# Attention core rescheduled: one-bank score units in three-slot PSUM rings, per-key-tile probability buffers, causal zeroing on GpSimd after the exponential, and later early-weight loads

A Trainium2 kernel in raw Bass, reviewed for correctness before it was run.

## The reference

~~~python
import numpy as np
import jax
import jax.numpy as jnp
def _softmax(x, axis=-1):
    return jax.nn.softmax(x, axis=axis)
def _gelu(x):
    return jax.nn.gelu(x, approximate=True)
def _silu(x):
    return jax.nn.silu(x)
def _sigmoid(x):
    return jax.nn.sigmoid(x)
def _layernorm(x, axis=-1, eps=1e-05):
    m = jnp.mean(x, axis=axis, keepdims=True)
    v = jnp.var(x, axis=axis, keepdims=True)
    return (x - m) / jnp.sqrt(v + eps)
def _scatter_add(tgt, idx, src, axis=0):
    return tgt.at[idx].add(src)
def _segment_sum(src, seg, n):
    return jax.ops.segment_sum(src, seg, n)
kernel_name = 'mk_seq_postln_d1_jaxref_r4_2e2900'
def setup_inputs(seed: int=0):
    np.random.seed(seed)
    _w = jnp.asarray
    def _L0_attn_setup():
        import jax, jax.numpy as jnp
        import numpy as np
        D_MODEL = 256
        N_HEADS = 16
        D_K = D_MODEL // N_HEADS
        D_V = D_MODEL // N_HEADS
        key = jax.random.key(seed)
        ks = jax.random.split(key, 9)
        B, S = (4, 512)
        s = 1.0 / np.sqrt(D_MODEL)
        return {'x': jax.random.normal(ks[0], (B, S, D_MODEL), dtype=jnp.float32), 'w_q': jax.random.uniform(ks[1], (D_MODEL, N_HEADS * D_K), jnp.float32, -s, s), 'b_q': jax.random.uniform(ks[2], (N_HEADS * D_K,), jnp.float32, -s, s), 'w_k': jax.random.uniform(ks[3], (D_MODEL, N_HEADS * D_K), jnp.float32, -s, s), 'b_k': jax.random.uniform(ks[4], (N_HEADS * D_K,), jnp.float32, -s, s), 'w_v': jax.random.uniform(ks[5], (D_MODEL, N_HEADS * D_V), jnp.float32, -s, s), 'b_v': jax.random.uniform(ks[6], (N_HEADS * D_V,), jnp.float32, -s, s), 'w_o': jax.random.uniform(ks[7], (N_HEADS * D_V, D_MODEL), jnp.float32, -s, s), 'b_o': jax.random.uniform(ks[8], (D_MODEL,), jnp.float32, -s, s)}
    _L0_attn_in = _L0_attn_setup()
    def _L0_ffn_setup():
        import jax, jax.numpy as jnp
        import numpy as np
        B, T, C, I, E = (4, 512, 256, 704, 7)
        def _swiglu(h, w1, w2, w3):
            return jax.nn.silu(h @ w1.T) * (h @ w3.T) @ w2.T
        key = jax.random.key(seed)
        ks = jax.random.split(key, 9)
        sc_c = 1.0 / np.sqrt(C)
        sc_i = 1.0 / np.sqrt(I)
        return {'x': jax.random.normal(ks[0], (B, T, C), jnp.float32), 'router_w': jax.random.normal(ks[1], (E, C), jnp.float32) * sc_c, 'routing_bias': jnp.zeros((E,), jnp.float32), 'sw1': jax.random.normal(ks[2], (I, C), jnp.float32) * sc_c, 'sw2': jax.random.normal(ks[3], (C, I), jnp.float32) * sc_i, 'sw3': jax.random.normal(ks[4], (I, C), jnp.float32) * sc_c, 'ew1': jax.random.normal(ks[5], (E, I, C), jnp.float32) * sc_c, 'ew2': jax.random.normal(ks[6], (E, C, I), jnp.float32) * sc_i, 'ew3': jax.random.normal(ks[7], (E, I, C), jnp.float32) * sc_c}
    _L0_ffn_in = _L0_ffn_setup()
    _d = {'L0_attn_x': _L0_attn_in['x'], 'L0_attn_w_q': _L0_attn_in['w_q'], 'L0_attn_b_q': _L0_attn_in['b_q'], 'L0_attn_w_k': _L0_attn_in['w_k'], 'L0_attn_b_k': _L0_attn_in['b_k'], 'L0_attn_w_v': _L0_attn_in['w_v'], 'L0_attn_b_v': _L0_attn_in['b_v'], 'L0_attn_w_o': _L0_attn_in['w_o'], 'L0_attn_b_o': _L0_attn_in['b_o'], 'L0_ffn_router_w': _L0_ffn_in['router_w'], 'L0_ffn_routing_bias': _L0_ffn_in['routing_bias'], 'L0_ffn_sw1': _L0_ffn_in['sw1'], 'L0_ffn_sw2': _L0_ffn_in['sw2'], 'L0_ffn_sw3': _L0_ffn_in['sw3'], 'L0_ffn_ew1': _L0_ffn_in['ew1'], 'L0_ffn_ew2': _L0_ffn_in['ew2'], 'L0_ffn_ew3': _L0_ffn_in['ew3']}
    _x0 = _d['L0_attn_x']
    _d['L0_attn_x'] = jax.random.normal(jax.random.fold_in(jax.random.key(seed), 1), (8, 512, 256), dtype=_x0.dtype)
    del _x0
    return _d
def reference(L0_attn_x, L0_attn_w_q, L0_attn_b_q, L0_attn_w_k, L0_attn_b_k, L0_attn_w_v, L0_attn_b_v, L0_attn_w_o, L0_attn_b_o, L0_ffn_router_w, L0_ffn_routing_bias, L0_ffn_sw1, L0_ffn_sw2, L0_ffn_sw3, L0_ffn_ew1, L0_ffn_ew2, L0_ffn_ew3):
    def _L0_attn_ref(x, w_q, b_q, w_k, b_k, w_v, b_v, w_o, b_o):
        import jax, jax.numpy as jnp
        import numpy as np
        D_MODEL = 256
        N_HEADS = 16
        D_K = D_MODEL // N_HEADS
        D_V = D_MODEL // N_HEADS
        B, S, _ = x.shape
        def split_heads(t, d):
            return t.reshape(B, S, N_HEADS, d).transpose(0, 2, 1, 3)
        q = split_heads(x @ w_q + b_q, D_K)
        k = split_heads(x @ w_k + b_k, D_K)
        v = split_heads(x @ w_v + b_v, D_V)
        scale = 1.0 / jnp.sqrt(jnp.asarray(D_K, x.dtype))
        scores = jnp.einsum('bhsd,bhtd->bhst', q, k) * scale
        causal = jnp.triu(jnp.ones((S, S), dtype=bool), k=1)
        scores = jnp.where(causal, -jnp.inf, scores)
        attn = jax.nn.softmax(scores, axis=-1)
        out = jnp.einsum('bhst,bhtd->bhsd', attn, v)
        out = out.transpose(0, 2, 1, 3).reshape(B, S, N_HEADS * D_V)
        return out @ w_o + b_o
    def _L0_ffn_ref(x, router_w, routing_bias, sw1, sw2, sw3, ew1, ew2, ew3):
        import jax, jax.numpy as jnp
        import numpy as np
        B, T, C, I, E = (4, 512, 256, 704, 7)
        def _swiglu(h, w1, w2, w3):
            return jax.nn.silu(h @ w1.T) * (h @ w3.T) @ w2.T
        b, t, c = x.shape
        shared_out = _swiglu(x, sw1, sw2, sw3)
        logits = jnp.clip(x @ router_w.T + routing_bias, -50.0, 50.0)
        probs = jax.nn.sigmoid(logits)
        num_switched = 1
        topk_probs, topk_idx = jax.lax.top_k(probs, num_switched)
        topk_probs = jnp.clip(topk_probs, 1e-08, 1.0 - 1e-08)
        xf = x.reshape(-1, c)
        sel = topk_idx.reshape(-1)
        p = topk_probs.reshape(-1)
        switched = jnp.zeros_like(xf)
        n_experts = ew1.shape[0]
        for e in range(n_experts):
            y = _swiglu(xf, ew1[e], ew2[e], ew3[e])
            w = jnp.where(sel == e, p, 0.0)
            switched = switched + w[:, None] * y
        switched = switched.reshape(b, t, c)
        total_weight = 0.5 + topk_probs.sum(axis=-1)
        total_weight = jnp.clip(total_weight[..., None] + 1e-08, 0.5, 2.0)
        return 0.5 / total_weight * shared_out + switched / total_weight
    x = L0_attn_x
    x = _layernorm(x + _L0_attn_ref(x, L0_attn_w_q, L0_attn_b_q, L0_attn_w_k, L0_attn_b_k, L0_attn_w_v, L0_attn_b_v, L0_attn_w_o, L0_attn_b_o), axis=-1)
    x = _layernorm(x + _L0_ffn_ref(x, L0_ffn_router_w, L0_ffn_routing_bias, L0_ffn_sw1, L0_ffn_sw2, L0_ffn_sw3, L0_ffn_ew1, L0_ffn_ew2, L0_ffn_ew3), axis=-1)
    return x
_drawn_inputs = setup_inputs
def setup_inputs(seed=0):
    import zlib
    import numpy as np
    out = dict(_drawn_inputs(seed))
    spreads = {'L0_ffn_routing_bias': (0.0, 0.1)}
    factors = {'L0_attn_b_q': 5.827, 'L0_attn_b_k': 8.0}
    for name, (base, spread) in spreads.items():
        noise = np.random.default_rng([zlib.crc32(name.encode()), seed]).standard_normal(out[name].shape)
        drawn = base * np.exp(spread * noise) if base else spread * noise
        out[name] = jnp.asarray(drawn.astype(out[name].dtype))
    for name, factor in factors.items():
        out[name] = (out[name] * factor).astype(out[name].dtype)
    return out
~~~

## The kernel before

This version passed the check below.

Parts that the change does not touch are left out, as marked.

~~~python
from contextlib import ExitStack
import concourse.bass as bass
from concourse import mybir
ALU = mybir.AluOpType
ACT = mybir.ActivationFunctionType
AX_X = mybir.AxisListType.X
F32 = mybir.dt.float32
BF16 = mybir.dt.bfloat16
I32 = mybir.dt.int32
U32 = mybir.dt.uint32
P = 128
B, S, D = 8, 512, 256
H, DH = 16, 16
TOK = B * S
TT = TOK // P
NT = S // P
KD = D // P
QH = 4
NQ = H // QH
QUADS = B * NQ
I, E = 704, 7
NW = E + 1
UP = 2 * I
KI = -(-I // P)
LAST = I - (KI - 1) * P
UPW, DNW = KD * UP, KI * D
SLOT = UPW + DNW
PIECE = I // 2
RT = TT + E
SORTED = RT * P
SCALE = 0.25
EPS = 1e-5
MASKED = -1e30
K_PARTS = (0, 0, 1, 1, 0, 2)
Q_PARTS = (0, 1, 0, 1, 2, 0)
NP_ = len(K_PARTS)
SR = NP_ * DH
SM = SR + 3
def wait(eng, sem, count):
    if not isinstance(count, int) or count > 0:
        eng.wait_ge(sem, count)
def block_kernel(nc, x, w_qkv, b_qk, b_v, w_o, b_o, w_r, b_r, w_sets, out):
    with ExitStack() as ctx:
        def sb(name, shape, dt=F32):
            return ctx.enter_context(nc.sbuf_tensor(name, shape, dt))
        def sem(name):
            return ctx.enter_context(nc.semaphore(name))
        qk_parts = nc.dram_tensor("qk_parts", [2, 3, QUADS * QH * DH, S], BF16, kind="Internal").ap()
        rows_in = nc.dram_tensor("rows_in", [TOK + SORTED, D], F32, kind="Internal").ap()
        rows_out = nc.dram_tensor("rows_out", [TOK + SORTED, D], F32, kind="Internal").ap()
        weights = sb("weights", [P, NW * SLOT])
        res = sb("res", [P, TT, D])
        work = sb("work", [P, 6144])
        EARLY = 4
        place = [EARLY * SLOT]
        def carve(words):
            at = place[0]
            place[0] += words
            assert place[0] <= NW * SLOT
            return weights[:, at:at + words]
        v_all = carve(B * NT * D).rearrange("p (b n c) -> p b n c", b=B, n=NT)
        shared_at = place[0]
        x_in = [carve(NT * D).rearrange("p (n c) -> p n c", n=NT) for _ in range(2)]
        xT = [carve(KD * S).rearrange("p (k n) -> p k n", k=KD) for _ in range(2)]
        qk32 = [carve(S) for _ in range(2)]
# ... lines 66 to 68 left out
        place[0] = shared_at
        q_st = [carve(QH * S // 2).bitcast(BF16).rearrange("p (h n) -> p h n", h=QH) for _ in range(NQ)]
        k_st = [carve(QH * S // 2).bitcast(BF16).rearrange("p (h n) -> p h n", h=QH) for _ in range(NQ)]
        place[0] = EARLY * SLOT
        RING = 4
        att_in = [carve(D) for _ in range(RING)]
        attT = [carve(D).rearrange("p (k n) -> p k n", k=KD) for _ in range(RING)]
        x_res = [carve(D) for _ in range(RING)]
        xb = [carve(D) for _ in range(RING)]
        hid = [carve(D) for _ in range(RING)]
        x1 = [carve(D) for _ in range(RING)]
        x1T = [carve(D).rearrange("p (k n) -> p k n", k=KD) for _ in range(RING)]
        y_own = weights[:, 0:TT * D].rearrange("p (t c) -> p t c", t=TT)
        probs = work[:, 0:4096].rearrange("p (j h n) -> p j h n", j=2, h=QH)
        o_sb = work[:, 4096:4608]
        v_ext = [work[:, 4608 + 512 * i:5120 + 512 * i].rearrange("p (n h d) -> p n h d", n=NT, h=QH) for i in range(2)]
        f_x = [work[:, 256 * i:256 * (i + 1)] for i in range(2)]
        f_xT = [work[:, 512 + 256 * i:768 + 256 * i].rearrange("p (k n) -> p k n", k=KD) for i in range(2)]
        f_s = work[:, 1024:1024 + I]
        f_h = [work[:, 1728 + I * i:1728 + I * (i + 1)] for i in range(2)]
        f_hT = [work[:, 3136 + KI * P * i:3136 + KI * P * (i + 1)].rearrange("p (k n) -> p k n", k=KI) for i in range(2)]
        f_y = [work[:, 4672 + 256 * i:4928 + 256 * i] for i in range(2)]
        ident = sb("ident", [P, P])
        ident_bf = sb("ident_bf", [P, P], BF16)
        zeros = sb("zeros", [P, D])
        ones = sb("ones", [P, P])
        mask_q = sb("mask_q", [P, P], BF16)
        mask_k = sb("mask_k", [P, P], BF16)
        before = sb("before", [P, P], BF16)
        ones_bf = sb("ones_bf", [P, P], BF16)
        bqk = sb("bqk", [P, 4])
        bv = sb("bv", [P, D])
        bo = sb("bo", [P, D])
        wo = sb("wo", [P, KD, D])
        wr = sb("wr", [P, KD, E])
        br = sb("br", [P, E])
        negmax = [sb(f"negmax{i}", [P, QH * NT]) for i in range(2)]
        m_rest = sb("m_rest", [P, QH * NT])
        m_parts = sb("m_parts", [P, P], BF16)
        m_rows = sb("m_rows", [3 * QH * NT, P], BF16)
        rden = sb("rden", [P, NT * QH])
        stats = [sb(f"stats{i}", [P, 8]) for i in range(RING)]
        std = [sb(f"std{i}", [P, 1]) for i in range(RING)]
        eps = sb("eps", [P, 1])
        rstd = [sb(f"rstd{i}", [P, 1]) for i in range(RING)]
        TE = TT * E
        grid = lambda t: t.rearrange("p (t e) -> p t e", t=TT)
# ... lines 116 to 128 left out
        ps = ctx.enter_context(nc.psum_tensor("ps", [P, 8, 512], F32))
# ... lines 130 to 143 left out
        parts_stored = [sem(f"parts_stored{i}") for i in range(2)]
        stack_loaded = [sem(f"stack_loaded{i}") for i in range(NQ)]
        ones_rows = sem("ones_rows")
        max_scored = sem("max_scored")
        max_found = sem("max_found")
        m_step = sem("m_step")
        m_split = sem("m_split")
        m_turned = sem("m_turned")
        m_copied = sem("m_copied")
        m_placed = sem("m_placed")
        scored = sem("scored")
        exped = sem("exped")
        v_ready = sem("v_ready")
        pv_done = sem("pv_done")
        o_copied = sem("o_copied")
        o_turned = sem("o_turned")
        rden_made = sem("rden_made")
        att_kept = sem("att_kept")
        w_loaded = [sem(f"w_loaded{i}") for i in range(2)]
        zero_rows = sem("zero_rows")
        x_res_in = [sem(f"x_res_in{i}") for i in range(RING)]
        att_staged = sem("att_staged")
# ... lines 166 to 200 left out
        y_stored = [sem(f"y_stored{i}") for i in range(2)]
        gathered = [sem(f"gathered{i}") for i in range(RING)]
        ysh_in = [sem(f"ysh_in{i}") for i in range(RING)]
        shared_added = sem("shared_added")
        fin_made = sem("fin_made")
        out_stored = [sem(f"out_stored{i}") for i in range(RING)]
        qk_rows = QH * DH
        qk_store = qk_parts.rearrange("w t r n -> w r t n")
        block = ctx.enter_context(nc.Block())
        U = 2 * NT
        STEPS = NQ * U
        M_TURN, S_LAG = 9, 12
        PV_LAG, O_COPY, O_TURN = S_LAG + 3, S_LAG + 10, S_LAG + 11
        def item(b, s, lag):
            d, n = divmod(s - lag, STEPS)
            if isinstance(b, int) and not 0 <= b + d < B:
                return None
            if lag == 0 and d < 0:
                return None
            return b + d, n
        CT = 8
        PROJ_LAG, NORM_LAG, STORE_LAG, X1_LAG, LOGIT_LAG = 1, 2, 3, 4, 5
        def tile_rounds(eng, body):
            def one(b):
                for s in range(CT):
                    def at(lag, b=b, s=s):
                        d, n = divmod(s - lag, CT)
                        if isinstance(b, int) and not 0 <= b + d < TT // CT:
                            return None
                        return (b + d) * CT + n, n, b + d
# ... lines 231 to 235 left out
        FT = TT + RT
        UP_LAG, DOWN_LAG = 1, 2
        STEADY = 4
# ... lines 239 to 256 left out
        def final_rounds(eng, body):
            for r in range(RING):
                body(r, r, 0)
            with eng.Fori(1, TT // RING) as i:
                for r in range(RING):
                    body(RING * i + r, r, i)
        def rounds(eng, body):
            def one(b):
                for s in range(STEPS):
# ... lines 266 to 271 left out
        def _(sp):
            for dst, src in ((bqk, b_qk), (bv, b_v), (bo, b_o), (br, b_r)):
                sp.dma_start(dst[:], src).then_inc(consts_in, 16)
            sp.dma_start(wo[:], w_o).then_inc(consts_in, 16)
            sp.dma_start(wr[:], w_r).then_inc(consts_in, 16)
            sp.dma_start(wqkv, w_qkv).then_inc(wqkv_in, 16)
            sp.wait_ge(pool_step, 5)
            sp.dma_start(rows_in[TOK:TOK + SORTED].rearrange("(t p) c -> p t c", p=P),
                         zeros[:].unsqueeze(1).broadcast_to([P, RT, D])).then_inc(zero_rows, 16)
            def proj_batch(i, par):
                b = 2 * i + par
                wait(sp, x_turned, b - 1)
                sp.dma_start(x_in[par], x[bass.ds(b * NT, NT)].rearrange("n p c -> p n c")).then_inc(x_loaded[par], 16)
            def store_batch(b):
                for m in range(4):
# ... lines 287 to 298 left out
            def load_stack(b, q):
                wait(sp, scored, U * (NQ * b + q - NQ + 1))
                for t in range(NP_):
                    for side, st, which in ((0, q_st, Q_PARTS), (1, k_st, K_PARTS)):
# ... lines 303 to 305 left out
            def place_max(b, q):
                sp.wait_ge(m_copied, NQ * b + q + 1)
                sp.dma_start(q_st[q][SR:SM].rearrange("p h n -> p (h n)"), m_rows[:]).then_inc(m_placed, 16)
            for i in range(2):
                sp.wait_ge(parts_stored[i], 16 * 2 * B)
# ... lines 311 to 325 left out
            def residual(at):
# ... lines 327 to 331 left out
                if t := at(STORE_LAG):
                    T, n, _ = t
                    sp.wait_ge(x1_made, T + 1)
                    sp.dma_start(rows_in[bass.ds(T * P, P)], x1[n % RING]).then_inc(x1_stored[n % RING], 16)
            tile_rounds(sp, residual)
            for r in range(RING):
                sp.wait_ge(x1_stored[r], 16 * TT // RING)
            def expert(s, par, shared):
                if inside(s, 0):
                    if isinstance(s, int) and s == TT:
                        sp.wait_ge(scattered, 16 * TT)
                    wait(sp, fx_turned, s - 1)
                    sp.dma_start(f_x[par], rows_in[bass.ds(s * P, P)]).then_inc(fx_loaded[par], 16)
                if inside(s, DOWN_LAG + 1):
                    t = s - DOWN_LAG - 1
                    sp.wait_ge(y_copied, t + 1)
                    sp.dma_start(rows_out[bass.ds(t * P, P)], f_y[1 - par]).then_inc(y_stored[1 - par], 16)
            ffn_steps(sp, expert, DOWN_LAG + 1)
            sp.wait_ge(h_turned, FT)
            def final(T, r, i):
                wait(sp, shared_added, T - RING + 1)
                sp.dma_start(x_res[r], rows_out[bass.ds(T * P, P)]).then_inc(ysh_in[r], 16)
            def final_store(T, r, i):
                sp.wait_ge(fin_made, T + 1)
                sp.dma_start(out[bass.ds(T * P, P)], x1[r]).then_inc(out_stored[r], 16)
            for r in range(RING):
                final(r, r, 0)
# ... lines 359 to 367 left out
        def _(pool):
            pool.memset(zeros[:], 0.0).then_inc(pool_step, 1)
            pool.memset(ones[:], 1.0).then_inc(pool_step, 1)
            pool.memset(ones_bf[:], 1.0).then_inc(pool_step, 1)
            pool.memset(m_parts[:], 0.0).then_inc(pool_step, 1)
            pool.memset(eps[:], EPS).then_inc(pool_step, 1)
            pool.wait_ge(pool_step, 5)
            z = zeros[:, 0:P]
            for dst in (ident, ident_bf):
                pool.affine_select(dst[:], z, [[-1, P]], ALU.not_equal, 1.0, 0, 1).then_inc(consts_made, 1)
            pool.affine_select(mask_q[:], z, [[-1, P]], ALU.is_ge, MASKED, 0, 1).then_inc(consts_made, 1)
            pool.affine_select(mask_k[:], z, [[1, P]], ALU.is_ge, MASKED, 0, -1).then_inc(consts_made, 1)
            pool.affine_select(before[:], ones[:], [[1, P]], ALU.is_gt, 0.0, 0, -1).then_inc(consts_made, 1)
            def middle(b):
                for m in range(4):
                    pool.wait_ge(rest_made, 4 * b + m + 1)
                    pool.tensor_tensor(parts[m % 2][:, 1], rest[m % 2], zeros[:, 0:1].broadcast_to([P, S]),
                                       ALU.add).then_inc(mid_made, 1)
            with pool.Fori(0, B) as b:
                middle(b)
            def attend(b):
                for q in range(NQ):
                    g = NQ * b + q
                    wait(pool, pv_done, NT * (g - 1) + 2 if not isinstance(g, int) or g > 1 else 0)
                    pool.wait_ge(v_kept, 2 * B)
                    pool.tensor_copy(v_ext[q % 2][:, :, :, 0:DH],
                                     v_all[:, bass.ds(b, 1), :, q * QH * DH:(q + 1) * QH * DH]
                                     .rearrange("p o n (h d) -> p (o n) h d", h=QH)).then_inc(v_ready, 1)
                    pool.wait_ge(max_found, U * (g + 1))
                    wait(pool, m_turned, g)
                    n = QH * NT
                    nm = negmax[q % 2]
                    none = zeros[:, 0:n]
                    pool.tensor_tensor(m_parts[:, 0:n], nm[:], none, ALU.add).then_inc(m_step, 1)
                    pool.wait_ge(m_step, 3 * g + 1)
                    pool.tensor_tensor(m_rest[:], nm[:], m_parts[:, 0:n], ALU.subtract).then_inc(m_step, 1)
                    pool.wait_ge(m_step, 3 * g + 2)
                    pool.tensor_tensor(m_parts[:, n:2 * n], m_rest[:], none, ALU.add).then_inc(m_step, 1)
                    pool.wait_ge(m_step, 3 * g + 3)
                    pool.tensor_tensor(m_parts[:, 2 * n:3 * n], m_rest[:], m_parts[:, n:2 * n],
                                       ALU.subtract).then_inc(m_split, 1)
            attend(0)
            with pool.Fori(1, B) as b:
                attend(b)
            pool.wait_ge(att_kept, QUADS)
            def residual(at):
                kept, new = at(STORE_LAG), at(0)
                if kept:
                    pool.wait_ge(x1_made, kept[0] + 1)
                if new:
                    T, n, b = new
                    r = n % RING
                    wait(pool, att_turned, T - RING + 1)
                    wait(pool, sum_made, T - RING + 1)
                    pool.wait_ge(x_res_in[r], 16 * (b * (CT // RING) + n // RING + 1))
                    pool.tensor_tensor(xb[r], x_res[r], bo[:], ALU.add).then_inc(xb_made, 1)
                    pool.tensor_copy(att_in[r], res[:, bass.ds(T, 1)].rearrange("p o c -> p (o c)")).then_inc(att_staged, 1)
                if kept:
                    T, n, _ = kept
                    pool.tensor_copy(res[:, bass.ds(T, 1)].rearrange("p o c -> p (o c)"), x1[n % RING]).then_inc(x1_kept, 1)
            tile_rounds(pool, residual)
            pool.iota(route[3], [[0, TT], [-1, E]], E + 1, 0, allow_small_or_imprecise_dtypes=True).then_inc(iotas_made, 1)
            pool.iota(step128, [[0, E], [P, TT]], 0, 0, allow_small_or_imprecise_dtypes=True).then_inc(iotas_made, 1)
            pool.iota(tile_no, [[1, RT], [0, E]], 0, 0, allow_small_or_imprecise_dtypes=True).then_inc(iotas_made, 1)
            pool.wait_ge(zero_rows, 16)
            pool.wait_ge(routed, 1)
            pool.wait_ge(x1_kept, TT)
            for T in range(TT):
                pool.indirect_dma_start(rows_in, bass.IndirectOffsetOnAxis(ap=pos[:, T:T + 1], axis=0),
                                        res[:, T], None).then_inc(scattered, 16)
            for i in range(2):
                pool.wait_ge(y_stored[i], 16 * ((FT + 1 - i) // 2))
            for T in range(TT):
                wait(pool, gathered[T % RING], 16 * (T // RING))
                pool.indirect_dma_start(y_own[:, T], None, rows_out,
                                        bass.IndirectOffsetOnAxis(ap=pos[:, T:T + 1], axis=0)
                                        ).then_inc(gathered[T % RING], 16)
        @block.scalar
        def _(act):
            for e in range(EARLY):
                act.dma_start(weights[:, e * SLOT:(e + 1) * SLOT], w_sets[e]).then_inc(w_loaded[0], 16)
            act.sem_inc(exped, 2)
            act.sem_inc(o_copied, 1)
            act.wait_ge(consts_in, 16 * 6)
            def project(i, par):
                b = 2 * i + par
                act.wait_ge(x_turned, b + 1)
                wait(act, v_projected, b - 1)
                for k in range(KD):
                    act.activation(xT[par][:, k], ps[:, k], ACT.Copy).then_inc(xT_copied, 1)
                for m in range(4):
                    n = 4 * b + m
                    act.wait_ge(qk_projected, n + 1)
                    wait(act, rest_made, n - 1)
                    act.activation(qk32[m % 2], ps[:, 2 + m], ACT.Identity, bias=bqk[:, m:m + 1]).then_inc(qk_read, 1)
                    if not isinstance(b, int) or n >= 2:
                        wait(act, parts_stored[m % 2], 16 * (2 * b + m // 2))
                    act.activation(parts[m % 2][:, 0], ps[:, 2 + m], ACT.Identity,
                                   bias=bqk[:, m:m + 1]).then_inc(qk_read, 1)
            project(0, 0)
            project(0, 1)
            with act.Fori(1, B // 2) as i:
                project(i, 0)
                project(i, 1)
            def step(b, s):
                if (t := item(b, s, O_COPY)) and t[1] % U == 0:
                    g = NQ * t[0] + t[1] // U
                    act.wait_ge(pv_done, NT * (g + 1) + 2)
                    act.wait_ge(o_turned, g + 1)
                    act.activation(o_sb, ps[:, 6], ACT.Copy).then_inc(o_copied, 1)
                if (t := item(b, s, S_LAG)):
                    g, u = NQ * t[0] + t[1] // U, t[1] % U
                    j, pair = u // 2, u % 2
                    act.wait_ge(scored, U * g + u + 1)
                    act.wait_ge(pv_done, NT * g + j + 1)
                    n = S - j * P
                    act.activation(probs[:, j % 2, 2 * pair:2 * pair + 2, 0:n],
                                   ps[:, 2 + 2 * (u % 2):4 + 2 * (u % 2), 0:n], ACT.Exp, scale=SCALE).then_inc(exped, 1)
                if (t := item(b, s, M_TURN)) and t[1] % U == 0:
                    g = NQ * t[0] + t[1] // U
                    act.wait_ge(m_turned, g + 1)
                    wait(act, m_placed, 16 * g)
                    n = 3 * QH * NT
                    act.activation(m_rows[:], ps[0:n, 7, 0:P // 2].bitcast(BF16), ACT.Copy).then_inc(m_copied, 1)
            rounds(act, step)
            def residual(at):
                if t := at(0):
# ... lines 495 to 546 left out
        def _(v):
            v.wait_ge(consts_in, 16 * 6)
            def project(b):
                for m in range(4):
# ... lines 551 to 557 left out
                v.wait_ge(v_projected, b + 1)
                dst = v_all[:, bass.ds(b, 1)].rearrange("p o (a n) c -> p (o a) n c", a=2)
                for a in range(2):
                    v.tensor_tensor(dst[:, a], ps[:, 6 + a].rearrange("p (n c) -> p n c", n=2),
                                    bv[:].unsqueeze(1).broadcast_to([P, 2, D]), ALU.add).then_inc(v_kept, 1)
            project(0)
            with v.Fori(1, B) as b:
                project(b)
            for i in range(2):
                v.wait_ge(parts_stored[i], 16 * 2 * B)
            v.wait_ge(v_projected, B)
            for q in range(NQ):
                v.memset(k_st[q][SR:SM], 1.0).then_inc(ones_rows, 1)
            for i in range(2):
                v.memset(v_ext[i][:, :, :, DH:2 * DH], 1.0).then_inc(ones_rows, 1)
            def step(b, s):
                if (t := item(b, s, 0)):
                    g, u = NQ * t[0] + t[1] // U, t[1] % U
                    i, pair = u // 2, u % 2
                    q = t[1] // U
                    v.wait_ge(max_scored, U * g + u + 1)
                    if u == 0:
                        wait(v, m_split, g - 1)
                    nm = negmax[q % 2][:].rearrange("p (h t) -> p h t", h=QH)
                    v.tensor_reduce(nm[:, 2 * pair:2 * pair + 2, i:i + 1], ps[:, 0:2, 0:(i + 1) * P], AX_X, ALU.max,
                                    negate=True).then_inc(max_found, 1)
                if (t := item(b, s, O_TURN + 1)) and t[1] % U == 0:
                    bb, q = t[0], t[1] // U
                    g = NQ * bb + q
                    v.wait_ge(o_turned, g + 2)
                    o = ps[:, 7].rearrange("p (t h d) -> p t h d", t=NT, h=QH)
                    v.reciprocal(rden[:].rearrange("p (t h) -> p t h", t=NT), o[:, :, :, DH]).then_inc(rden_made, 1)
                    v.wait_ge(rden_made, g + 1)
                    dst = res[:, bass.ds(NT * bb, NT), q * QH * DH:(q + 1) * QH * DH]
                    v.tensor_tensor(dst.rearrange("p t (h d) -> p t h d", h=QH), o[:, :, :, 0:DH],
                                    rden[:].rearrange("p (t h) -> p t h", t=NT).unsqueeze(3)
                                    .broadcast_to([P, NT, QH, DH]), ALU.mult).then_inc(att_kept, 1)
            rounds(v, step)
            v.wait_ge(consts_in, 16 * 6)
            def residual(at):
                new, old = at(PROJ_LAG), at(NORM_LAG)
                if old:
                    v.wait_ge(stats_made, old[0] + 1)
                if new:
                    T, n, _ = new
                    v.wait_ge(out_projected, T + 1)
                    v.wait_ge(xb_made, T + 1)
                    v.tensor_tensor(hid[n % RING], ps[:, 2 + n % 2, 0:D], xb[n % RING], ALU.add).then_inc(sum_made, 1)
                if old:
                    st = stats[old[1] % RING]
# ... lines 608 to 634 left out
            link(v.tensor_tensor(r0, ps[:, 6, 0:TE].rearrange("p (t e) -> p t e", t=TT), over_t(br[:]), ALU.add))
            v.tensor_scalar(r1, r0, 50.0, -50.0, ALU.min, ALU.max).then_inc(logits_clipped, 1)
            v.wait_ge(probs_made, 1)
            v.wait_ge(iotas_made, 3)
# ... lines 639 to 665 left out
            link(v.tensor_reduce(tile_e[:], tile_ge[:, :, 0:E - 1], AX_X, ALU.add))
            v.tensor_scalar(tile_expert[:], tile_e[:], 1.0, None, ALU.add).then_inc(routed, 1)
            def expert(s, par, shared):
                if inside(s, DOWN_LAG):
# ... lines 670 to 690 left out
            def final(T, r, i):
# ... lines 692 to 695 left out
                v.scalar_tensor_tensor(xb[r], x_res[r], share[:, bass.ds(T, 1)], tile_of(res, T), ALU.mult, ALU.add
                                       ).then_inc(shared_added, 1)
                if not first:
                    v.bn_aggr(stats[last][:, 6:8], stats[last][:, 0:6]).then_inc(var_made, 1)
                v.wait_ge(shared_added, T + 1)
                v.wait_ge(gathered[r], 16 * (i + 1))
                v.scalar_tensor_tensor(hid[r], tile_of(y_own, T), gate[:, bass.ds(T, 1)], xb[r], ALU.mult, ALU.add
                                       ).then_inc(sum_made, 1)
                v.wait_ge(sum_made, TT + T + 1)
                v.bn_stats(stats[r][:, 0:6], hid[r]).then_inc(stats_made, 1)
                if not first:
                    normalize(T - 1, last, i if r else i - 1)
            final_rounds(v, final)
            v.wait_ge(stats_made, 2 * TT)
            v.bn_aggr(stats[RING - 1][:, 6:8], stats[RING - 1][:, 0:6]).then_inc(var_made, 1)
            normalize(TT - 1, RING - 1, TT // RING - 1)
        @block.tensor
        def _(pe):
            pe.sem_inc(pv_done, 2)
            pe.sem_inc(o_turned, 1)
            pe.wait_ge(consts_made, 5)
            pe.wait_ge(consts_in, 16 * 6)
            pe.wait_ge(wqkv_in, 16)
            def project(i, par):
                b = 2 * i + par
                pe.wait_ge(x_loaded[par], 16 * (i + 1))
                wait(pe, xT_copied, KD * b)
                for k in range(KD):
                    for n in range(NT):
                        mm = pe.transpose(ps[:, k, n * P:(n + 1) * P], x_in[par][:, n, k * P:(k + 1) * P], ident[:])
                mm.then_inc(x_turned, 1)
                pe.wait_ge(xT_copied, KD * (b + 1))
                for m in range(4):
                    wait(pe, qk_read, 2 * (4 * b + m - 3))
                    for k in range(KD):
                        mm = pe.matmul(ps[:, 2 + m], wqkv[:, k, m * P:(m + 1) * P], xT[par][:, k],
                                       start=k == 0, stop=k == KD - 1)
                    mm.then_inc(qk_projected, 1)
                wait(pe, v_kept, 2 * b)
                for n in range(NT):
                    for k in range(KD):
                        mm = pe.matmul(ps[:, 6 + n // 2, (n % 2) * D:(n % 2 + 1) * D], xT[par][:, k, n * P:(n + 1) * P],
                                       wqkv[:, k, 2 * D:3 * D], start=k == 0, stop=k == KD - 1)
                mm.then_inc(v_projected, 1)
            project(0, 0)
            project(0, 1)
            with pe.Fori(1, B // 2) as i:
                project(i, 0)
                project(i, 1)
            pe.wait_ge(v_kept, 2 * B)
            pe.wait_ge(qk_read, 8 * B)
            pe.wait_ge(ones_rows, NQ + 2)
            def step(b, s):
                if (t := item(b, s, 0)):
                    g, q, u = NQ * t[0] + t[1] // U, t[1] // U, t[1] % U
                    i, pair = u // 2, u % 2
                    if u == 0:
                        pe.wait_ge(stack_loaded[q], 16 * 2 * NP_ * (t[0] + 1))
                    wait(pe, max_found, U * g + u)
                    n = (i + 1) * P
                    for a in range(2):
                        h = 2 * pair + a
                        pe.matmul(ps[:, a, 0:n], q_st[q][0:SR, h, i * P:n], k_st[q][0:SR, h, 0:n], start=True, stop=False)
                        mm = pe.matmul(ps[:, a, i * P:n], ident_bf[:], mask_q[:], start=False, stop=True)
                    mm.then_inc(max_scored, 1)
                if (t := item(b, s, S_LAG)):
                    g, q, u = NQ * t[0] + t[1] // U, t[1] // U, t[1] % U
                    j, pair = u // 2, u % 2
                    if u == 0:
                        pe.wait_ge(m_placed, 16 * (g + 1))
                    pe.wait_ge(exped, U * g + u + 1)
                    n = S - j * P
                    for a in range(2):
                        h = 2 * pair + a
                        dst = ps[:, 2 + 2 * (u % 2) + a]
                        pe.matmul(dst[:, 0:n], k_st[q][0:SM, h, j * P:(j + 1) * P], q_st[q][0:SM, h, j * P:S],
                                  start=True, stop=False)
                        mm = pe.matmul(dst[:, 0:P], ident_bf[:], mask_k[:], start=False, stop=True)
                    mm.then_inc(scored, 1)
                if (t := item(b, s, PV_LAG)) and t[1] % 2 == 0:
                    g, q, j = NQ * t[0] + t[1] // U, t[1] // U, t[1] % U // 2
                    pe.wait_ge(exped, U * g + 2 * j + 4)
                    if j == 0:
                        pe.wait_ge(v_ready, g + 1)
                        pe.wait_ge(o_copied, g + 1)
                    for h in range(QH):
                        mm = pe.matmul(ps[32 * h:32 * h + 32, 6, j * P:S], v_ext[q % 2][:, j, h],
                                       probs[:, j % 2, h, 0:S - j * P], start=j == 0, stop=j == NT - 1)
                    mm.then_inc(pv_done, 1)
                if (t := item(b, s, M_TURN)) and t[1] % U == 0:
                    g = NQ * t[0] + t[1] // U
                    pe.wait_ge(m_split, g + 1)
                    wait(pe, att_kept, g - 1)
                    pe.transpose(ps[:, 7, 0:P // 2].bitcast(BF16), m_parts[:], ident_bf[:]).then_inc(m_turned, 1)
                if (t := item(b, s, O_TURN)) and t[1] % U == 0:
                    g = NQ * t[0] + t[1] // U
                    pe.wait_ge(o_copied, g + 2)
                    wait(pe, att_kept, g)
                    pe.wait_ge(m_copied, min(g + 2, QUADS) if isinstance(g, int) else g + 2)
                    for n in range(NT):
                        mm = pe.transpose(ps[:, 7, n * P:(n + 1) * P], o_sb[:, n * P:(n + 1) * P], ident[:])
                    mm.then_inc(o_turned, 1)
            rounds(pe, step)
            pe.wait_ge(att_kept, QUADS)
            def residual(at):
                if t := at(0):
# ... lines 802 to 804 left out
                    for k in range(KD):
                        mm = pe.transpose(ps[:, n % 2, k * P:(k + 1) * P], att_in[n % RING][:, k * P:(k + 1) * P], ident[:])
                    mm.then_inc(att_turned, 1)
                if t := at(PROJ_LAG):
                    T, n, _ = t
                    pe.wait_ge(attT_copied, T + 1)
                    wait(pe, sum_made, T - 1)
                    for k in range(KD):
                        mm = pe.matmul(ps[:, 2 + n % 2, 0:D], attT[n % RING][:, k], wo[:, k], start=k == 0, stop=k == KD - 1)
                    mm.then_inc(out_projected, 1)
                if t := at(X1_LAG):
                    T, n, _ = t
                    pe.wait_ge(x1_made, T + 1)
                    wait(pe, x1T_copied, T - 1)
                    for k in range(KD):
                        mm = pe.transpose(ps[:, 4 + n % 2, k * P:(k + 1) * P], x1[n % RING][:, k * P:(k + 1) * P], ident[:])
                    mm.then_inc(x1_turned, 1)
                if t := at(LOGIT_LAG):
                    T, n, _ = t
                    pe.wait_ge(x1T_copied, T + 1)
                    for k in range(KD):
                        mm = pe.matmul(ps[:, 6, bass.ds(T * E, E)], x1T[n % RING][:, k], wr[:, k], start=k == 0, stop=k == KD - 1)
                    mm.then_inc(logits_made, 1)
            tile_rounds(pe, residual)
            def rank_tokens():
                pe.wait_ge(onehot_made, 1)
                pe.matmul(ps[:, 0, 0:TE], before[:], onehot_bf, start=True, stop=False)
                for T in range(TT - 1):
                    left = TT - 1 - T
                    pe.matmul(ps[:, 0, (T + 1) * E:TE].rearrange("p (t e) -> p t e", t=left), ones_bf[:],
                              onehot_bf[:, T * E:(T + 1) * E].unsqueeze(1).broadcast_to([P, left, E]),
                              start=False, stop=T == TT - 2)
                pe.matmul(ps[:, 1, 0:TE], ones_bf[:], onehot_bf, start=True, stop=True).then_inc(counted, 1)
            rank_tokens()
            pe.wait_ge(routed, 1)
            pe.wait_ge(w_loaded[0], 16 * EARLY)
            def expert(s, par, shared):
                if isinstance(s, int) and s == TT:
                    pe.wait_ge(w_loaded[1], 16 * (NW - EARLY))
                if inside(s, 0):
                    pe.wait_ge(fx_loaded[par], 8 * (s - par) + 16)
                    wait(pe, fxT_copied, s)
                    for k in range(KD):
                        mm = pe.transpose(ps[:, 0, k * P:(k + 1) * P], f_x[par][:, k * P:(k + 1) * P], ident[:])
                    mm.then_inc(fx_turned, 1)
                if inside(s, DOWN_LAG):
                    t = s - DOWN_LAG
# ... lines 852 to 854 left out
                    for k in range(KI):
                        n = P if k < KI - 1 else LAST
                        mm = pe.transpose(ps[0:n, 5 + k // 4, k % 4 * P:(k % 4 + 1) * P], f_h[par][:, k * P:k * P + n], ident[:])
                    mm.then_inc(h_turned, 1)
                if inside(s, UP_LAG):
                    t = s - UP_LAG
# ... lines 861 to 864 left out
                    for half, bank, read, made in ((0, 1, silu_made, gate_up), (1, 3, h_made, lin_up)):
                        wait(pe, read, t)
                        for k in range(KD):
                            for a in range(2):
                                mm = pe.matmul(ps[:, bank + a, 0:PIECE], f_xT[1 - par][:, k],
                                               weights[:, bass.ds(at + k * UP + half * I + a * PIECE, PIECE)],
                                               start=k == 0, stop=k == KD - 1)
                        mm.then_inc(made, 1)
                if inside(s, DOWN_LAG):
                    t = s - DOWN_LAG
# ... lines 875 to 880 left out
                    for k in range(KI):
                        n = P if k < KI - 1 else LAST
                        mm = pe.matmul(ps[:, 7, 0:D], f_hT[par][0:n, k], weights[0:n, bass.ds(at + UPW + k * D, D)],
                                       start=k == 0, stop=k == KI - 1)
                    mm.then_inc(y_made, 1)
            ffn_steps(pe, expert, DOWN_LAG)
def kernel(**inputs):
# ... lines 888 to 917 left out
    for name, t in laid.items():
        arrays[f"in_{name}"] = np.ascontiguousarray(t)
        args[name] = nc.dram_tensor(f"in_{name}", t.shape, mb.dt.float32, kind="ExternalInput").ap()
    out = nc.dram_tensor("out_rows", (TOK, D), mb.dt.float32, kind="ExternalOutput").ap()
# ... lines 922 to 925 left out
~~~

## The change

The change splits each quad's score work into twelve units that each fill at most one PSUM bank. The max pass rotates through banks 0–2 and the exponential pass through banks 3–5. The additive key mask on the tensor engine is replaced by a GpSimd select that zeroes the diagonal block's future keys after the exponential, and each key tile gets its own packed probability buffer. GpSimd joins the common software-pipelined step schedule, and the early weight loads are issued after the first activations so those are not delayed.

~~~diff
--- before.py
+++ after.py
@@ -49,9 +49,9 @@
         rows_in = nc.dram_tensor("rows_in", [TOK + SORTED, D], F32, kind="Internal").ap()
         rows_out = nc.dram_tensor("rows_out", [TOK + SORTED, D], F32, kind="Internal").ap()
         weights = sb("weights", [P, NW * SLOT])
         res = sb("res", [P, TT, D])
-        work = sb("work", [P, 6144])
+        work = sb("work", [P, 6656])
         EARLY = 4
         place = [EARLY * SLOT]
         def carve(words):
             at = place[0]
@@ -78,11 +78,12 @@
         hid = [carve(D) for _ in range(RING)]
         x1 = [carve(D) for _ in range(RING)]
         x1T = [carve(D).rearrange("p (k n) -> p k n", k=KD) for _ in range(RING)]
         y_own = weights[:, 0:TT * D].rearrange("p (t c) -> p t c", t=TT)
-        probs = work[:, 0:4096].rearrange("p (j h n) -> p j h n", j=2, h=QH)
-        o_sb = work[:, 4096:4608]
-        v_ext = [work[:, 4608 + 512 * i:5120 + 512 * i].rearrange("p (n h d) -> p n h d", n=NT, h=QH) for i in range(2)]
+        p_at = [QH * (j * S - P * j * (j - 1) // 2) for j in range(NT + 1)]
+        probs = [work[:, p_at[j]:p_at[j + 1]].rearrange("p (h n) -> p h n", h=QH) for j in range(NT)]
+        o_sb = work[:, 5120:5632]
+        v_ext = [work[:, 5632 + 512 * i:6144 + 512 * i].rearrange("p (n h d) -> p n h d", n=NT, h=QH) for i in range(2)]
         f_x = [work[:, 256 * i:256 * (i + 1)] for i in range(2)]
         f_xT = [work[:, 512 + 256 * i:768 + 256 * i].rearrange("p (k n) -> p k n", k=KD) for i in range(2)]
         f_s = work[:, 1024:1024 + I]
         f_h = [work[:, 1728 + I * i:1728 + I * (i + 1)] for i in range(2)]
@@ -92,9 +93,8 @@
         ident_bf = sb("ident_bf", [P, P], BF16)
         zeros = sb("zeros", [P, D])
         ones = sb("ones", [P, P])
         mask_q = sb("mask_q", [P, P], BF16)
-        mask_k = sb("mask_k", [P, P], BF16)
         before = sb("before", [P, P], BF16)
         ones_bf = sb("ones_bf", [P, P], BF16)
         bqk = sb("bqk", [P, 4])
         bv = sb("bv", [P, D])
@@ -102,8 +102,9 @@
         wo = sb("wo", [P, KD, D])
         wr = sb("wr", [P, KD, E])
         br = sb("br", [P, E])
         negmax = [sb(f"negmax{i}", [P, QH * NT]) for i in range(2)]
+        idle = sb("idle", [P, 1])
         m_rest = sb("m_rest", [P, QH * NT])
         m_parts = sb("m_parts", [P, P], BF16)
         m_rows = sb("m_rows", [3 * QH * NT, P], BF16)
         rden = sb("rden", [P, NT * QH])
@@ -152,8 +153,9 @@
         m_copied = sem("m_copied")
         m_placed = sem("m_placed")
         scored = sem("scored")
         exped = sem("exped")
+        masked = sem("masked")
         v_ready = sem("v_ready")
         pv_done = sem("pv_done")
         o_copied = sem("o_copied")
         o_turned = sem("o_turned")
@@ -206,12 +208,17 @@
         out_stored = [sem(f"out_stored{i}") for i in range(RING)]
         qk_rows = QH * DH
         qk_store = qk_parts.rearrange("w t r n -> w r t n")
         block = ctx.enter_context(nc.Block())
-        U = 2 * NT
+        M_UNITS = [(i, h, n) for i in range(NT) for n in (2 if i < NT // 2 else 1,) for h in range(0, QH, n)]
+        S_UNITS = [(j, h, n) for j in range(NT) for n in (1 if j < NT // 2 else 2,) for h in range(0, QH, n)]
+        U = len(M_UNITS)
+        SLOTS = 3
         STEPS = NQ * U
-        M_TURN, S_LAG = 9, 12
-        PV_LAG, O_COPY, O_TURN = S_LAG + 3, S_LAG + 10, S_LAG + 11
+        assert STEPS % SLOTS == 0
+        S_LAST = {max(u for u in range(U) if S_UNITS[u][0] == j): j for j in range(NT)}
+        M_TURN, S_LAG, V_LAG = 17, 22, 16
+        PV_LAG, O_COPY, O_TURN = S_LAG + 3, S_LAG + 15, S_LAG + 16
         def item(b, s, lag):
             d, n = divmod(s - lag, STEPS)
             if isinstance(b, int) and not 0 <= b + d < B:
                 return None
@@ -375,25 +382,33 @@
             z = zeros[:, 0:P]
             for dst in (ident, ident_bf):
                 pool.affine_select(dst[:], z, [[-1, P]], ALU.not_equal, 1.0, 0, 1).then_inc(consts_made, 1)
             pool.affine_select(mask_q[:], z, [[-1, P]], ALU.is_ge, MASKED, 0, 1).then_inc(consts_made, 1)
-            pool.affine_select(mask_k[:], z, [[1, P]], ALU.is_ge, MASKED, 0, -1).then_inc(consts_made, 1)
             pool.affine_select(before[:], ones[:], [[1, P]], ALU.is_gt, 0.0, 0, -1).then_inc(consts_made, 1)
             def middle(b):
                 for m in range(4):
                     pool.wait_ge(rest_made, 4 * b + m + 1)
                     pool.tensor_tensor(parts[m % 2][:, 1], rest[m % 2], zeros[:, 0:1].broadcast_to([P, S]),
                                        ALU.add).then_inc(mid_made, 1)
             with pool.Fori(0, B) as b:
                 middle(b)
-            def attend(b):
-                for q in range(NQ):
-                    g = NQ * b + q
-                    wait(pool, pv_done, NT * (g - 1) + 2 if not isinstance(g, int) or g > 1 else 0)
+            def attend(b, s):
+                if (t := item(b, s, V_LAG)) and t[1] % U == 0:
+                    g, q = NQ * t[0] + t[1] // U, t[1] // U
+                    wait(pool, pv_done, NT * g if not isinstance(g, int) or g > 1 else 0)
                     pool.wait_ge(v_kept, 2 * B)
                     pool.tensor_copy(v_ext[q % 2][:, :, :, 0:DH],
-                                     v_all[:, bass.ds(b, 1), :, q * QH * DH:(q + 1) * QH * DH]
+                                     v_all[:, bass.ds(t[0], 1), :, q * QH * DH:(q + 1) * QH * DH]
                                      .rearrange("p o n (h d) -> p (o n) h d", h=QH)).then_inc(v_ready, 1)
+                if (t := item(b, s, S_LAG)) and t[1] % U in S_LAST:
+                    g, j = NQ * t[0] + t[1] // U, S_LAST[t[1] % U]
+                    wait(pool, masked, NT * g + j)
+                    pool.wait_ge(exped, U * g + t[1] % U + 1 + SLOTS)
+                    pool.tensor_tensor(idle[:], zeros[:, 0:1], zeros[:, 0:1], ALU.add)
+                    diagonal = probs[j][:, :, 0:P]
+                    pool.affine_select(diagonal, diagonal, [[0, QH], [1, P]], ALU.is_ge, 0.0, 0, -1).then_inc(masked, 1)
+                if (t := item(b, s, U - 1)) and t[1] % U == 0:
+                    g, q = NQ * t[0] + t[1] // U, t[1] // U
                     pool.wait_ge(max_found, U * (g + 1))
                     wait(pool, m_turned, g)
                     n = QH * NT
                     nm = negmax[q % 2]
@@ -405,11 +420,9 @@
                     pool.tensor_tensor(m_parts[:, n:2 * n], m_rest[:], none, ALU.add).then_inc(m_step, 1)
                     pool.wait_ge(m_step, 3 * g + 3)
                     pool.tensor_tensor(m_parts[:, 2 * n:3 * n], m_rest[:], m_parts[:, n:2 * n],
                                        ALU.subtract).then_inc(m_split, 1)
-            attend(0)
-            with pool.Fori(1, B) as b:
-                attend(b)
+            rounds(pool, attend)
             pool.wait_ge(att_kept, QUADS)
             def residual(at):
                 kept, new = at(STORE_LAG), at(0)
                 if kept:
@@ -443,13 +456,15 @@
                                         bass.IndirectOffsetOnAxis(ap=pos[:, T:T + 1], axis=0)
                                         ).then_inc(gathered[T % RING], 16)
         @block.scalar
         def _(act):
+            act.sem_inc(exped, SLOTS)
+            act.sem_inc(o_copied, 1)
+            act.wait_ge(consts_in, 16 * 6)
+            for i in range(2):
+                act.wait_ge(x_loaded[i], 16)
             for e in range(EARLY):
                 act.dma_start(weights[:, e * SLOT:(e + 1) * SLOT], w_sets[e]).then_inc(w_loaded[0], 16)
-            act.sem_inc(exped, 2)
-            act.sem_inc(o_copied, 1)
-            act.wait_ge(consts_in, 16 * 6)
             def project(i, par):
                 b = 2 * i + par
                 act.wait_ge(x_turned, b + 1)
                 wait(act, v_projected, b - 1)
@@ -471,19 +486,19 @@
                 project(i, 1)
             def step(b, s):
                 if (t := item(b, s, O_COPY)) and t[1] % U == 0:
                     g = NQ * t[0] + t[1] // U
-                    act.wait_ge(pv_done, NT * (g + 1) + 2)
+                    act.wait_ge(pv_done, NT * (g + 2))
                     act.wait_ge(o_turned, g + 1)
                     act.activation(o_sb, ps[:, 6], ACT.Copy).then_inc(o_copied, 1)
                 if (t := item(b, s, S_LAG)):
                     g, u = NQ * t[0] + t[1] // U, t[1] % U
-                    j, pair = u // 2, u % 2
+                    j, h, n = S_UNITS[u]
+                    w = S - j * P
                     act.wait_ge(scored, U * g + u + 1)
                     act.wait_ge(pv_done, NT * g + j + 1)
-                    n = S - j * P
-                    act.activation(probs[:, j % 2, 2 * pair:2 * pair + 2, 0:n],
-                                   ps[:, 2 + 2 * (u % 2):4 + 2 * (u % 2), 0:n], ACT.Exp, scale=SCALE).then_inc(exped, 1)
+                    act.activation(probs[j][:, h:h + n], ps[:, 3 + t[1] % SLOTS, 0:n * w].rearrange("p (h n) -> p h n", h=n),
+                                   ACT.Exp, scale=SCALE).then_inc(exped, 1)
                 if (t := item(b, s, M_TURN)) and t[1] % U == 0:
                     g = NQ * t[0] + t[1] // U
                     act.wait_ge(m_turned, g + 1)
                     wait(act, m_placed, 16 * g)
@@ -571,17 +586,17 @@
             for i in range(2):
                 v.memset(v_ext[i][:, :, :, DH:2 * DH], 1.0).then_inc(ones_rows, 1)
             def step(b, s):
                 if (t := item(b, s, 0)):
-                    g, u = NQ * t[0] + t[1] // U, t[1] % U
-                    i, pair = u // 2, u % 2
-                    q = t[1] // U
+                    g, q, u = NQ * t[0] + t[1] // U, t[1] // U, t[1] % U
+                    i, h, n = M_UNITS[u]
+                    w = (i + 1) * P
                     v.wait_ge(max_scored, U * g + u + 1)
                     if u == 0:
                         wait(v, m_split, g - 1)
                     nm = negmax[q % 2][:].rearrange("p (h t) -> p h t", h=QH)
-                    v.tensor_reduce(nm[:, 2 * pair:2 * pair + 2, i:i + 1], ps[:, 0:2, 0:(i + 1) * P], AX_X, ALU.max,
-                                    negate=True).then_inc(max_found, 1)
+                    v.tensor_reduce(nm[:, h:h + n, i:i + 1], ps[:, t[1] % SLOTS, 0:n * w].rearrange("p (h n) -> p h n", h=n),
+                                    AX_X, ALU.max, negate=True).then_inc(max_found, 1)
                 if (t := item(b, s, O_TURN + 1)) and t[1] % U == 0:
                     bb, q = t[0], t[1] // U
                     g = NQ * bb + q
                     v.wait_ge(o_turned, g + 2)
@@ -710,11 +725,11 @@
             v.bn_aggr(stats[RING - 1][:, 6:8], stats[RING - 1][:, 0:6]).then_inc(var_made, 1)
             normalize(TT - 1, RING - 1, TT // RING - 1)
         @block.tensor
         def _(pe):
-            pe.sem_inc(pv_done, 2)
+            pe.sem_inc(pv_done, NT)
             pe.sem_inc(o_turned, 1)
-            pe.wait_ge(consts_made, 5)
+            pe.wait_ge(consts_made, 4)
             pe.wait_ge(consts_in, 16 * 6)
             pe.wait_ge(wqkv_in, 16)
             def project(i, par):
                 b = 2 * i + par
@@ -747,41 +762,39 @@
             pe.wait_ge(ones_rows, NQ + 2)
             def step(b, s):
                 if (t := item(b, s, 0)):
                     g, q, u = NQ * t[0] + t[1] // U, t[1] // U, t[1] % U
-                    i, pair = u // 2, u % 2
+                    i, h0, n = M_UNITS[u]
+                    w = (i + 1) * P
                     if u == 0:
                         pe.wait_ge(stack_loaded[q], 16 * 2 * NP_ * (t[0] + 1))
-                    wait(pe, max_found, U * g + u)
-                    n = (i + 1) * P
-                    for a in range(2):
-                        h = 2 * pair + a
-                        pe.matmul(ps[:, a, 0:n], q_st[q][0:SR, h, i * P:n], k_st[q][0:SR, h, 0:n], start=True, stop=False)
-                        mm = pe.matmul(ps[:, a, i * P:n], ident_bf[:], mask_q[:], start=False, stop=True)
+                    if not isinstance(g, int) or U * g + u >= SLOTS:
+                        pe.wait_ge(max_found, U * g + u + 1 - SLOTS)
+                    for a in range(n):
+                        dst = ps[:, t[1] % SLOTS, a * w:(a + 1) * w]
+                        pe.matmul(dst, q_st[q][0:SR, h0 + a, i * P:w], k_st[q][0:SR, h0 + a, 0:w], start=True, stop=False)
+                        mm = pe.matmul(dst[:, i * P:w], ident_bf[:], mask_q[:], start=False, stop=True)
                     mm.then_inc(max_scored, 1)
                 if (t := item(b, s, S_LAG)):
                     g, q, u = NQ * t[0] + t[1] // U, t[1] // U, t[1] % U
-                    j, pair = u // 2, u % 2
+                    j, h0, n = S_UNITS[u]
+                    w = S - j * P
                     if u == 0:
                         pe.wait_ge(m_placed, 16 * (g + 1))
                     pe.wait_ge(exped, U * g + u + 1)
-                    n = S - j * P
-                    for a in range(2):
-                        h = 2 * pair + a
-                        dst = ps[:, 2 + 2 * (u % 2) + a]
-                        pe.matmul(dst[:, 0:n], k_st[q][0:SM, h, j * P:(j + 1) * P], q_st[q][0:SM, h, j * P:S],
-                                  start=True, stop=False)
-                        mm = pe.matmul(dst[:, 0:P], ident_bf[:], mask_k[:], start=False, stop=True)
+                    for a in range(n):
+                        mm = pe.matmul(ps[:, 3 + t[1] % SLOTS, a * w:(a + 1) * w], k_st[q][0:SM, h0 + a, j * P:(j + 1) * P],
+                                       q_st[q][0:SM, h0 + a, j * P:S], start=True, stop=True)
                     mm.then_inc(scored, 1)
-                if (t := item(b, s, PV_LAG)) and t[1] % 2 == 0:
-                    g, q, j = NQ * t[0] + t[1] // U, t[1] // U, t[1] % U // 2
-                    pe.wait_ge(exped, U * g + 2 * j + 4)
+                if (t := item(b, s, PV_LAG)) and t[1] % U in S_LAST:
+                    g, q, j = NQ * t[0] + t[1] // U, t[1] // U, S_LAST[t[1] % U]
+                    pe.wait_ge(masked, NT * g + j + 1)
                     if j == 0:
                         pe.wait_ge(v_ready, g + 1)
                         pe.wait_ge(o_copied, g + 1)
                     for h in range(QH):
                         mm = pe.matmul(ps[32 * h:32 * h + 32, 6, j * P:S], v_ext[q % 2][:, j, h],
-                                       probs[:, j % 2, h, 0:S - j * P], start=j == 0, stop=j == NT - 1)
+                                       probs[j][:, h], start=j == 0, stop=j == NT - 1)
                     mm.then_inc(pv_done, 1)
                 if (t := item(b, s, M_TURN)) and t[1] % U == 0:
                     g = NQ * t[0] + t[1] // U
                     pe.wait_ge(m_split, g + 1)
~~~

## The check

The check is the build for the chip, then a run in the instruction-level simulator with its race detector on. The run must end, and the outputs must be finite and agree with the reference within bounds. The ways it can end:

A. it passes
B. a data race: two accesses to the same memory (SBUF, PSUM or DRAM) that nothing orders, a PSUM bank conflict among them
C. a semaphore race: a wait that different increments can meet, or an increment or clear that is not ordered with a wait and can change what the wait sees
D. deadlock or hang: instructions wait on each other for ever, whether the build finds the cycle, the simulator stops, or the run times out
E. NaN or inf turns up in an output or on the way
F. wrong values: finite, but they differ from the reference by more than the check allows
G. a read of memory that was never written or still holds another tile's data, or an access out of bounds
H. the build refuses the kernel: no space, an operand or instruction that the hardware rules do not allow, or a check of the builder such as low-precision accumulation
I. the chip stops the program with an error

## The review, before the run

**Units and shapes.** `M_UNITS` and `S_UNITS` both have 12 entries, so `U`=12 and `STEPS`=48. 48 is divisible by 3, so `t[1] % SLOTS` is the same as the global unit number mod 3 across batches. The widest unit is 512 fp32, one bank. `S_LAST` is {3:0, 7:1, 9:2, 11:3}. `p_at` is 0, 2048, 3584, 4608, 5120, which matches 4×512, 4×384, 4×256 and 4×128. `o_sb` and `v_ext` follow it and end at 6656, the new size of `work`.

**PSUM rings.** For unit G, PE waits `max_found >= G+1-SLOTS`, so DVE has finished unit G-3. On the other ring, `exped` starts at 3 and PE waits G+1, so the exponential of G-3 is done. Two heads in one bank each use `start=True`. The Trainium skill's PSUM page says this clears bits and not data, and the first head's group is already closed. The v projection already relies on this.

**probs.** ACT waits `pv_done >= NT*g + j + 1`. With the initial 4, that means PV(g-1, j) has finished. GpSimd waits `exped >= U*g + u + 1 + SLOTS`, the last unit of tile j. PE waits `masked >= NT*g + j + 1`. The chain ACT, GpSimd, PE, ACT is closed.

**v_ext.** The copy waits `NT*g`, that is PV(g-2, 3), for the same parity. PE waits `v_ready`.

**Banks 6 and 7.**
- `O_COPY` waits `NT*(g+2)`, which is all of g's PV. PV at j=0 waits `o_copied >= g+1`.
- O_TURN(g) runs at time 12g+38. The last M_TURN before it is g+1, at 12g+29, matching `m_copied` g+2.
- M_TURN(g) runs at 12g+17. The last O_TURN before it is g-2, at 12g+14, matching `att_kept` g-1.

**Deadlock.** Every wait points back in step time:

| Event for quad g | Step time |
|---|---|
| split | 12g+11 |
| V copy | 12g+16 |
| M_TURN | 12g+17 |
| first S | 12g+22 |
| masks | 12g+25, 29, 31, 33 |
| PVs | 12g+28, 32, 34, 36 |
| O_COPY | 12g+37 |
| O_TURN | 12g+38 |
| att | 12g+39 |

GpSimd's three jobs never share a step. The V copy now follows the split, but its wait, PV(g-2, 3), lies at 12g+12. The largest lag, 39, is below 48, so a one-round tail drains everything. SP's `load_stack` uses `U` and therefore scales.

**Startup.** `consts_made` is now 4, and four `affine_select` calls remain. ACT waits for both `x_loaded` semaphores. `proj_batch` for b=0 and b=1 has no effective wait (counts -1 and 0), which reads as prefetching both. If SP stored batch 0 before loading batch 1, this would hang. The hidden lines decide, but the `b - 1` wait only makes sense with prefetch.

**Numerics.** Future keys are now exponentiated before zeroing. Scaled scores have a spread well below 1, so no overflow is near. The select keeps query column ≥ key partition, the same pattern as the old `mask_k`. The denominator comes from the ones columns of `v_ext` after masking, so it is consistent.

**Uninitialised reads.** Each select runs after all heads of its tile are written, and PE reads exactly the packed width.

**Least trusted place.** `pool.tensor_tensor(idle[:], ...)` has no increment, while the other visible non-PE compute instructions signal. Successive `idle` writes are separated only by `wait(pool, masked, NT*g + j)`, through the select that follows each one. With completion in order on one engine this is ordered. `idle` is never read, and each core rewrites its own partitions.

**Space.** `work` grows by 2048 bytes while `mask_k` frees 256. Visible tensors come to about 206,860 bytes per partition, against about 208 KiB usable by the SBUF page. That leaves about 6 KB for the hidden routing tiles, whose names used without `[:]` suggest that many are views.

Chances: A 0.81, B 0.06, C 0.01, D 0.04, E 0.005, F 0.02, G 0.01, H 0.04, I 0.005.

Forecast: A

## The result

The version passed the check.

## An earlier try

An earlier version of this change failed with a data race:

~~~text
RaceCondition: Single-core race (core 0)
WRITE(idle) without proper synchronization with prior op WRITE(idle) which is Pool instruction #67, but this WRITE is only synchronized with Pool instructions through #65.
Prior Instruction I-1003 :  PL TensorTensor wait:S[exped]>=11 out=[dt.float32@idle_set:[[1, 128], [1, 1]]] in=[dt.float32@zeros_set:[[256, 128], [1, 1]], dt.float32@zeros_set:[[256, 128], [1, 1]]] op=AluOpType.add 
Current Instruction I-1006 :  PL TensorTensor wait:S[exped]>=13 out=[dt.float32@idle_set:[[1, 128], [1, 1]]] in=[dt.float32@zeros_set:[[256, 128], [1, 1]], dt.float32@zeros_set:[[256, 128], [1, 1]]] op=AluOpType.add 
~~~

From that version to this one:

~~~diff
--- before.py
+++ after.py
@@ -395,18 +395,19 @@
                 if (t := item(b, s, V_LAG)) and t[1] % U == 0:
                     g, q = NQ * t[0] + t[1] // U, t[1] // U
                     wait(pool, pv_done, NT * g if not isinstance(g, int) or g > 1 else 0)
                     pool.wait_ge(v_kept, 2 * B)
                     pool.tensor_copy(v_ext[q % 2][:, :, :, 0:DH],
                                      v_all[:, bass.ds(t[0], 1), :, q * QH * DH:(q + 1) * QH * DH]
                                      .rearrange("p o n (h d) -> p (o n) h d", h=QH)).then_inc(v_ready, 1)
                 if (t := item(b, s, S_LAG)) and t[1] % U in S_LAST:
                     g, j = NQ * t[0] + t[1] // U, S_LAST[t[1] % U]
+                    wait(pool, masked, NT * g + j)
                     pool.wait_ge(exped, U * g + t[1] % U + 1 + SLOTS)
                     pool.tensor_tensor(idle[:], zeros[:, 0:1], zeros[:, 0:1], ALU.add)
                     diagonal = probs[j][:, :, 0:P]
                     pool.affine_select(diagonal, diagonal, [[0, QH], [1, P]], ALU.is_ge, 0.0, 0, -1).then_inc(masked, 1)
                 if (t := item(b, s, U - 1)) and t[1] % U == 0:
                     g, q = NQ * t[0] + t[1] // U, t[1] // U
                     pool.wait_ge(max_found, U * (g + 1))
                     wait(pool, m_turned, g)
                     n = QH * NT
~~~

## Why

**The `idle` writes.** The earlier try decides this place. Its only code difference is the missing `wait(pool, masked, NT * g + j)`, and it failed on two writes of `idle`.

For quad 0, the wait `U * g + t[1] % U + 1 + SLOTS` gives 7, 11, 13 and 15 for j = 0 to 3. The message's 11 and 13 are therefore j = 1 and j = 2.

The step numbers suggest why that pair was caught. PV of j = 0 sits at step 28 and waits for `masked`. PE reaches score unit 7 only at step 29, so `exped` at 11 already implies the first select is done.

PV of j = 1 sits at step 32, after score unit 9 at step 31. So `exped` at 13 says nothing about the second select.

The added line makes Pool wait for the previous select, which follows the previous `idle` write in Pool order. This version, with the line, passed.

**`probs`.** Three waits close the loop:

- ACT waits `act.wait_ge(pv_done, NT * g + j + 1)`. With the preload of 4, that is the previous quad's PV of the same j.
- Pool waits for the last unit of the tile, preload included.
- PE waits `pe.wait_ge(masked, NT * g + j + 1)`.

Dropping `+ SLOTS` would let the select start three units early, while ACT may still be writing that tile (not run).

**Score rings.** PE waits for `max_found` of U*g + u + 1 - SLOTS, so unit G-3 has been read from its bank. `exped` starts at SLOTS, so `exped` at G+1 also means unit G-3 is done. STEPS is 48, a multiple of 3, so the slot rotation carries across batches.

**`pv_done` preload.** `pe.sem_inc(pv_done, NT)` matches `act.wait_ge(pv_done, NT * (g + 2))`. The end of quad g brings the count to exactly 4g + 8.

A preload left at 2 would reach only 4g + 6. In code order ACT's copy of quad g (step 12g + 37) precedes PE's first PV of g+1 (step 12g + 40). ACT would wait for two more PVs, while that PV waits for `o_copied` at g + 2, which is ACT's copy. That is a deadlock (not run).

**Constants.** Two identities, `mask_q` and `before` give four increments, and PE waits for 4. The old count of 5 would have hung PE (not run).

**`v_ext` and banks 6 and 7.** The copy's `NT * g` covers PV through quad g-2, the last user of that parity. The quad's turn and output turn alternate on bank 7 through `att_kept` and `m_copied`.

**Masking after the exponential.** PE reads the tile only after the select, and the ones columns of `v_ext` take the denominator from the same masked tile. The passing values agree with this.

**What is not settled.** Why `idle` exists is not shown. The tool text shows only that its instruction carried the `exped` wait. That Pool #65 was the first select is an inference from the steps: only the V copy of quad 1 (step 28) lies between that select and `idle` #67. The body of `rounds` is left out. Its tail, and the start-up wait on `x_loaded`, are settled only by the run ending.

## On a chip

No chip run is shown. The Trainium skill's GPSIMD Engine Reference says consecutive Pool instructions are no barrier between the eight cores. The `idle` write and the select touch different tensors, so that hazard does not arise between them; that reading rests on their access patterns and was not tested on silicon.

## The review in hindsight

The forecast was right. The deciding step was "Successive `idle` writes are separated only by `wait(pool, masked, NT*g + j)`": the review named `idle` as the least trusted place, found the line that orders every pair of its writes and kept A. The earlier try failed exactly there with that line absent.

The review stopped short of showing that the line is needed. Setting PV of j = 1 (step 32) beside score unit 9 (step 31) would have shown that no other wait carries the order to the next write. Its "only" is too strong for j = 0 and j = 1, where the PE chain orders the two writes as well.

Two steps rested on less than they claimed. "a one-round tail drains everything" depends on the body of `rounds`, which is left out, and the review did not say so. "Scaled scores have a spread well below 1" came without a calculation. Neither changed the outcome.

## What to carry to other kernels

A scratch tile that is only ever written still needs its successive writes ordered; the race detector reported such a pair even though both writes came from one engine. When a chain through other engines seems to supply that order, check it for every trip, because the lags can make it hold for one pair and fail for the next. When a semaphore's preload or number of producers changes, recompute every wait on it with real numbers.
